# A change to a kernel

A Trainium2 kernel in raw Bass. Each change is traced through the code before it is run; then its result is given, and at the end why.

## The inputs

From the reference program:

~~~python
kernel_name = 'mk_hybrid_d1_jaxref_r8_0e1078'
~~~

The reference program's inputs, by name, type and shape:

~~~text
L0_attn_a_x: float32 [16, 256, 128]
L0_attn_a_Wqkv: float32 [384, 128]
L0_attn_a_bqkv: float32 [384]
L0_attn_a_Wproj: float32 [128, 128]
L0_attn_a_bproj: float32 [128]
L0_attn_a_qn_w: float32 [8]
L0_attn_a_kn_w: float32 [8]
L0_attn_b_Wq: float32 [128, 128]
L0_attn_b_Wk: float32 [128, 128]
L0_attn_b_Wv: float32 [128, 128]
L0_attn_b_Wo: float32 [128, 128]
L0_attn_b_lambda_q1: float32 [8]
L0_attn_b_lambda_k1: float32 [8]
L0_attn_b_lambda_q2: float32 [8]
L0_attn_b_lambda_k2: float32 [8]
L0_ffn_gate_w: float32 [8, 128]
L0_ffn_w1: float32 [8, 128, 128]
L0_ffn_w2: float32 [8, 128, 128]
L0_ffn_w3: float32 [8, 128, 128]
L0_ffn_w1s: float32 [1, 128, 128]
L0_ffn_w2s: float32 [1, 128, 128]
L0_ffn_w3s: float32 [1, 128, 128]
~~~

## The kernel

This version passes the check below. Parts that the changes do not touch are left out, as marked.

~~~python
from contextlib import ExitStack
import numpy as np
import concourse.bass as bass
from concourse import mybir
F32 = mybir.dt.float32
F32R = mybir.dt.float32r
I32 = mybir.dt.int32
U32 = mybir.dt.uint32
ALU = mybir.AluOpType
ACT = mybir.ActivationFunctionType
AX = mybir.AxisListType
P = 128
# ... lines 13 to 21 left out
E = 8
NCH, CH = 8, 512
UNITS = 16
class Events:
# ... lines 26 to 34 left out
    def upto(self, n, j=None):
        value = (n * self.per + (self.per if j is None else j)).at
        return max(value, 0) if isinstance(value, int) else value
class Step:
# ... lines 39 to 47 left out
    def at(self):
# ... lines 49 to 55 left out
def setup(nc, ctx, g, d):
    x_view = d["x"].rearrange("b (c p) d -> p (b c) d", p=P)
    small_loads = [
# ... lines 59 to 64 left out
        (g.identity[:], d["identity"]),
# ... lines 66 to 70 left out
    late_loads = [
# ... lines 72 to 75 left out
        (g.select_raw[:], d["select"]),
        (g.w2[:, 0:E, :], d["w2"].rearrange("e p n -> p e n")),
        (g.w2[:, E, :], d["w2s"][0]),
        (g.iota[:], d["iota"]),
        (g.gate[:], d["gate_wT"]),
# ... lines 81 to 100 left out
    with nc.Block() as block:
# ... lines 102 to 119 left out
        def _(act):
# ... lines 121 to 123 left out
            act.activation(g.rstd[0][:], g.rstd[0][:], ACT.Sqrt).then_inc(dev_ready, 1)
# ... lines 125 to 127 left out
        def _(dve):
# ... lines 129 to 141 left out
            dve.tensor_scalar(g.rstd[0][:], mv[:, :, 1], LN_EPS, None, ALU.add).then_inc(var_ready, 1)
# ... lines 143 to 146 left out
            dve.tensor_reduce(tiny[:, 0:2], tiny[:, 24:40].rearrange("p (a b) -> p a b", a=2),
                              AX.X, ALU.add).then_inc(dots_ready, 1)
# ... lines 149 to 155 left out
            step(dve.tensor_scalar(g.minus_lam[:], tiny[:, 4:5], -LAMBDA_INIT, None, ALU.add))
            dve.wait_ge(dev_ready, 1)
            step(dve.reciprocal(g.rstd[0][:], g.rstd[0][:]))
STAGE_A = {"norm": 3, "xb": 3, "xt": 2, "qkv": 2, "xt_sb": 2, "qkv_sb": 2, "square": 2, "sums": 2, "newton": 2,
           "operands": 2, "lo": 2, "v": 1, "kt": 1, "qp": 1, "kt_sb": 1, "qp_sb": 1, "otr": -1, "atr": -1, "pj": -1,
           "tokens": -1, "at_sb": -1, "residual": -1, "rstd": -1}
AT_A = {
# ... lines 163 to 165 left out
    "residual": (11,), "newton": (6,), "lo": (9,), "xb": (29,), "rstd": (14,),
}
def attention_a(nc, ctx, g, psum):
# ... lines 169 to 171 left out
    mean, rstd = g.mean[0], g.rstd[0]
    mean_next, rstd_next = g.mean[1], g.rstd[1]
    wqkv, wout = g.wqkv_a, g.wproj
    X2 = g.x[:, :, :].rearrange("p (n c) d -> p n (c d)", c=2)
    def ev(name, per):
        return Events(ctx, nc, f"a_{name}", per)
# ... lines 178 to 181 left out
    probs, ot, an, at = g.s_probs, g.s_ot, g.s_an, g.s_at
# ... lines 183 to 186 left out
    S = [bank(i) for i in range(4)]
    PV = bank(4)[:, 0:SEQ]
    QK, XB, OB = bank(5), bank(6), bank(7)
    xn_sb, xt_mm, xt_sb = ev("xn_sb", 2), ev("xt_mm", 1), ev("xt_sb", 1)
    xb_sb = ev("xb_sb", 1)
    qkv_mm, qkv_sb, v_sb = ev("qkv_mm", 2), ev("qkv_sb", 2), ev("v_sb", 1)
    sq_sb, ss_sb, seed, newton = ev("sq_sb", 1), ev("ss_sb", 1), ev("seed", 4), ev("newton", 12)
    qh_sb, hi_sb, lo_sb = ev("qh_sb", 2), ev("hi_sb", 2), ev("lo_sb", 2)
    kt_mm, kt_sb, qp_mm, qp_sb = ev("kt_mm", 2), ev("kt_sb", 2), ev("qp_mm", 2), ev("qp_sb", 2)
    s_mm, ex_sb, pv_mm, ot_sb = ev("s_mm", HEADS), ev("ex_sb", NEX), ev("pv_mm", 4), ev("ot_sb", 4)
    otr_mm, otr_used = ev("otr_mm", 2), ev("otr_used", 2)
    rs_sb = ev("rs_sb", 2)
    atr_mm, at_sb, pj_mm, x_sb = ev("atr_mm", 1), ev("at_sb", 1), ev("pj_mm", 1), ev("x_sb", 1)
    bn_sb, mv_sb, vare_sb, rstd_sb = ev("bn_sb", 1), ev("mv_sb", 1), ev("vare_sb", 1), ev("rstd_sb", 1)
    w_hi_sb = ev("w_hi_sb", 2)
# ... lines 202 to 204 left out
    def tensor(pe):
        def turn(dst, src):
            for q in range(4):
                ins = pe.transpose(dst[:, q * P:(q + 1) * P], src[:, q * P:(q + 1) * P], g.identity[:])
            return ins
        def body(n, k, part=range(HEADS)):
# ... lines 211 to 250 left out
            def x_turn(m, km):
                pe.wait_ge(xn_sb.sem, xn_sb.upto(m))
                pe.wait_ge(qkv_sb.sem, qkv_sb.upto(m - 1))
                for c in range(2):
                    ins = pe.transpose(XB[:, c * P:(c + 1) * P], xn[:, km % 2, c, :], g.identity[:])
# ... lines 256 to 261 left out
            def o_turn(m, km, c):
                pe.wait_ge(ot_sb.sem, ot_sb.upto(m))
                pe.wait_ge(x_sb.sem, x_sb.upto(m - 1))
                pe.wait_ge(otr_used.sem, otr_used.upto(m, c))
                for q in range(4):
                    ins = pe.transpose(OB[:, q * P:(q + 1) * P], ot[:, km % 2, q, c * P:(c + 1) * P],
                                       g.identity[:])
                ins.then_inc(otr_mm.sem, 1)
            def a_turn(m, km):
                pe.wait_ge(otr_used.sem, otr_used.upto(m))
                for c in range(2):
                    ins = pe.transpose(OB[:, c * P:(c + 1) * P], an[:, c, :], g.identity[:])
                ins.then_inc(atr_mm.sem, 1)
            def out_project(m, km):
                pe.wait_ge(at_sb.sem, at_sb.upto(m))
                for c in range(2):
                    ins = pe.matmul(OB[:, c * P:(c + 1) * P], at[:, c * P:(c + 1) * P], wout[:],
# ... lines 279 to 305 left out
    def scalar(act):
        def four(ap):
            return ap.rearrange("p (q t) -> p q t", q=4)
        def body(n, k, part=range(HEADS)):
# ... lines 310 to 320 left out
            for h in part:
                if att and h % EH == EH - 1:
                    exps(h)
                for c in range(2):
                    for off in due("kt_sb", c, h, k):
                        m, km = n + off, k + off
                        act.wait_ge(kt_mm.sem, kt_mm.upto(m, c + 1))
                        act.activation(kt[:, km % 2, :, c * P:(c + 1) * P], four(QK),
                                       ACT.Copy).then_inc(kt_sb.sem, 1)
                for off in due("xt_sb", 0, h, k):
# ... lines 331 to 333 left out
                    act.activation(xt[:], XB[:, 0:SEQ], ACT.Copy).then_inc(xt_sb.sem, 1)
# ... lines 335 to 340 left out
                for off in due("at_sb", 0, h, k):
                    m, km = n + off, k + off
                    act.wait_ge(atr_mm.sem, atr_mm.upto(m))
                    act.activation(at[:], OB[:, 0:SEQ], ACT.Copy).then_inc(at_sb.sem, 1)
        return body
    def gpsimd(pool):
        def body(n, k, part=range(HEADS)):
# ... lines 348 to 352 left out
            for h in part:
                for off in due("xb", 0, h, k):
                    m = n + off
                    pool.wait_ge(xn_sb.sem, xn_sb.upto(m))
                    pool.tensor_tensor(X2[:, m.at, :].rearrange("p (c d) -> p c d", c=2),
                                       X2[:, m.at, :].rearrange("p (c d) -> p c d", c=2),
                                       bc(g.bproj[:].unsqueeze(1), [P, 2, DIM]), ALU.add).then_inc(xb_sb.sem, 1)
                for off in due("newton", 0, h, k):
# ... lines 361 to 363 left out
                    for _ in range(3):
                        for o, u, w, op in ((yt, y, y, ALU.mult), (yt, yt, vh, ALU.mult),
                                            (yt, yt, g.three_halves, ALU.add), (y, y, yt, ALU.mult)):
# ... lines 367 to 378 left out
                for off in due("rstd", 0, h, k):
                    m = n + off
                    pool.wait_ge(vare_sb.sem, vare_sb.upto(m))
                    pool.tensor_tensor(rstd_next[:, :].rearrange("p (n c) -> p n c", c=2)[:, m.at, :],
                                       g.s_vare[:], g.minus_half[:, 0:2], ALU.pow).then_inc(rstd_sb.sem, 1)
        return body
    def vector(dve):
        def body(n, k, part=range(HEADS)):
            att, out = 0 <= k < NSEQ, 0 <= k - 1 < NSEQ
            def normalise(m, km):
                dve.wait_ge(xt_mm.sem, xt_mm.upto(m - 2))
                for c in range(2):
                    dve.tensor_scalar(xn[:, km % 2, c, :], g.x[:, ((m) * 2 + c).at, :],
                                      pair_of(mean, m, c), pair_of(rstd, m, c),
# ... lines 393 to 413 left out
            def first_guess(m):
# ... lines 415 to 417 left out
                dve.tensor_reduce(ss[:], sq[:].rearrange("p (h d) -> p h d", d=HD),
                                  AX.X, ALU.add).then_inc(ss_sb.sem, 1)
                dve.wait_ge(ss_sb.sem, ss_sb.upto(m))
                dve.tensor_scalar(g.s_v[:], ss[:], 1.0 / HD, RMS_EPS_A, ALU.mult, ALU.add
# ... lines 422 to 427 left out
                dve.tensor_scalar(y[:].bitcast(I32), g.s_i[:], -1.0, float(0x5F3759DF),
                                  ALU.mult, ALU.add).then_inc(seed.sem, 1)
# ... lines 430 to 438 left out
            def residual(m):
                dve.wait_ge(pj_mm.sem, pj_mm.upto(m))
                dve.wait_ge(xb_sb.sem, xb_sb.upto(m))
                dve.tensor_tensor(X2[:, (m).at, :], OB[:, 0:SEQ], X2[:, (m).at, :],
                                  ALU.add).then_inc(x_sb.sem, 1)
                dve.wait_ge(x_sb.sem, x_sb.upto(m))
                dve.wait_ge(rstd_sb.sem, rstd_sb.upto(m - 1))
                dve.memset(g.s_pad[:, 3:4], 0.0)
                for c in range(2):
                    ins = dve.bn_stats(g.s_bn[:, c, :], g.x[:, (m * 2 + c).at, :])
# ... lines 449 to 455 left out
                dve.tensor_scalar(g.s_vare[:], g.s_mv[:, 0:2, 1], LN_EPS, None, ALU.add).then_inc(vare_sb.sem, 1)
                dve.tensor_copy(mean_next[:, :].rearrange("p (n c) -> p n c", c=2)[:, (m).at, :],
# ... lines 458 to 463 left out
            if k == 12:
# ... lines 465 to 467 left out
                dve.tensor_copy(g.select[:], g.select_raw[:])
            for h in part:
# ... lines 470 to 478 left out
                for c in range(2):
                    for off in due("tokens", c, h, k):
                        tokens(n + off, k + off, c)
                    for off in due("qkv_sb", c, h, k):
# ... lines 483 to 486 left out
                        dve.tensor_tensor(qkv[:, km % 2, :, c, :],
                                          XB[:, 0:3 * P].rearrange("p (a d) -> p a d", a=3),
                                          g.bqkv[:].rearrange("p (a d) -> p a d", a=3),
                                          ALU.add).then_inc(qkv_sb.sem, 1)
# ... lines 491 to 503 left out
                for off in due("residual", 0, h, k):
                    residual(n + off)
# ... lines 506 to 510 left out
def pair_of(ap, n, c):
    return ap[:, :].rearrange("p (n c) -> p n c", c=2)[:, n.at, c:c + 1]
STAGE_B = {"norm": 4, "xt": 3, "qkv": 3, "rot": 3, "sum": 2, "split": 2, "lo": 2, "kt": 2, "qp": 2, "max": 2, "v": 1,
           "qf": 1, "otr": -1, "tokens": -1, "sq2": -1, "mean": -1, "pow": -1, "head": -1, "atr": -1, "pj": -1,
           "residual": -1, "rstd": -1}
AT_B = {
# ... lines 517 to 519 left out
    "pj": (14,), "residual": (15,), "rstd": (15,),
}
PAIRS = HEADS // 2
def attention_b(nc, ctx, g, psum, before):
    VW = 16
    mean, rstd = g.mean[2], g.rstd[2]
    mean_next, rstd_next = g.mean[3], g.rstd[3]
    wqkv, wout = g.wqkv_b, g.wo
    X2 = g.x[:, :, :].rearrange("p (n c) d -> p n (c d)", c=2)
    def ev(name, per):
        return Events(ctx, nc, f"b_{name}", per)
# ... lines 531 to 534 left out
    probs, ot, an, at = g.s_probs, g.s_ot, g.s_an, g.s_at
# ... lines 536 to 539 left out
    M, S = psum[:, 1024:2048], psum[:, 2048:3072]
    filled = ev("filled", 1)
    xn_sb, xt_mm, xt_sb = ev("xn_sb", 2), ev("xt_mm", 1), ev("xt_sb", 1)
    qkv_mm, qkv_sb, v_sb = ev("qkv_mm", 2), ev("qkv_sb", 2), ev("v_sb", 1)
    rot, qh_sb, hi_sb, lo_sb = ev("rot", 2), ev("qh_sb", 1), ev("hi_sb", 2), ev("lo_sb", 2)
    kt_mm, kt_sb, qp_mm, qp_sb = ev("kt_mm", 2), ev("kt_sb", 2), ev("qp_mm", 2), ev("qp_sb", 2)
    mx_mm, mx_sb, qf_mm, qf_sb = ev("mx_mm", PAIRS), ev("mx_sb", PAIRS), ev("qf_mm", 2), ev("qf_sb", 2)
    s_mm, ex_sb, pv_mm, ot_sb = ev("s_mm", PAIRS), ev("ex_sb", PAIRS), ev("pv_mm", 4), ev("ot_sb", 4)
    otr_mm, otr_used = ev("otr_mm", 2), ev("otr_used", 2)
    rs_sb, a2_sb = ev("rs_sb", 4), ev("a2_sb", 2)
    sq2_sb, ms_sb, var_sb, inv2_sb = ev("sq2_sb", 1), ev("ms_sb", 1), ev("var_sb", 1), ev("inv2_sb", 1)
    an_sb, atr_mm, at_sb, pj_mm, x_sb = ev("an_sb", 1), ev("atr_mm", 1), ev("at_sb", 1), ev("pj_mm", 1), ev("x_sb", 1)
    bn_sb, mv_sb, vare_sb, rstd_sb = ev("bn_sb", 1), ev("mv_sb", 1), ev("vare_sb", 1), ev("rstd_sb", 1)
# ... lines 553 to 557 left out
    def tensor(pe):
        def turn(src, p):
            for q in range(2):
                for c in range(2):
                    ins = pe.transpose(QK[:, (2 * q + c) * P:(2 * q + c + 1) * P],
                                       src[:, c, (2 * p + q) * P:(2 * p + q + 1) * P], g.identity[:])
            return ins
        def body(n, k, part=range(HEADS)):
# ... lines 566 to 578 left out
            def max_waits(m, km, i):
                if km == 0 and i == 0:
                    pe.wait_ge(before.h_sb.sem, before.h_sb.upto(Step(None, 0, NCH - 1)))
# ... lines 582 to 603 left out
            def k_turn(m, km, p):
                if p == 1:
                    pe.wait_ge(qp_sb.sem, qp_sb.upto(m))
                else:
# ... lines 608 to 610 left out
                    else:
                        pe.wait_ge(before.xe_sb.sem, before.xe_sb.upto(Step(None, 0, NCH - 1)))
# ... lines 613 to 631 left out
            def x_turn(m, km):
                pe.wait_ge(xn_sb.sem, xn_sb.upto(m))
                if km == 0:
                    pe.wait_ge(before.st_sb.sem, before.st_sb.upto(Step(None, 0, NCH - 1)))
                else:
                    pe.wait_ge(qkv_sb.sem, qkv_sb.upto(m - 1))
                for c in range(2):
                    ins = pe.transpose(XB[:, c * P:(c + 1) * P], xn[:, km % 2, c, :], g.identity[:])
# ... lines 640 to 647 left out
            def o_turn(m, km, c):
                pe.wait_ge(ot_sb.sem, ot_sb.upto(m))
                pe.wait_ge(x_sb.sem, x_sb.upto(m - 1))
                pe.wait_ge(otr_used.sem, otr_used.upto(m, c))
                for q in range(4):
                    ins = pe.transpose(OB[:, q * P:(q + 1) * P], ot[:, km % 2, q, c * P:(c + 1) * P],
                                       g.identity[:])
                ins.then_inc(otr_mm.sem, 1)
            def a_turn(m, km):
                pe.wait_ge(otr_used.sem, otr_used.upto(m))
                pe.wait_ge(an_sb.sem, an_sb.upto(m))
                for c in range(2):
                    ins = pe.transpose(OB[:, c * P:(c + 1) * P], an[:, c, :], g.identity[:])
                ins.then_inc(atr_mm.sem, 1)
            def out_project(m, km):
                pe.wait_ge(at_sb.sem, at_sb.upto(m))
                for c in range(2):
                    ins = pe.matmul(OB[:, c * P:(c + 1) * P], at[:, c * P:(c + 1) * P], wout[:],
# ... lines 666 to 706 left out
    def scalar(act):
        def body(n, k, part=range(HEADS)):
# ... lines 709 to 717 left out
            def o_keep(m, km, q):
# ... lines 719 to 721 left out
                act.activation(ot[:, km % 2, q, :], PV, ACT.Copy).then_inc(ot_sb.sem, 1)
            for h in part:
# ... lines 724 to 730 left out
                for p in range(2):
                    for off in due("qf", p, h, k):
                        m, km = n + off, k + off
                        act.wait_ge(qf_mm.sem, qf_mm.upto(m, p + 1))
                        act.activation(half(qt[:, km % 2], p), QK, ACT.Copy).then_inc(qf_sb.sem, 1)
                    for off in due("kt", p, h, k):
                        m, km = n + off, k + off
                        act.wait_ge(kt_mm.sem, kt_mm.upto(m, p + 1))
                        act.activation(half(kt[:, km % 2], p), QK, ACT.Copy).then_inc(kt_sb.sem, 1)
                    for off in due("qp", p, h, k):
# ... lines 741 to 743 left out
                        act.activation(half(qp, p), QK, ACT.Copy).then_inc(qp_sb.sem, 1)
                for off in due("xt", 0, h, k):
# ... lines 746 to 748 left out
                    act.activation(xt[:], XB[:, 0:SEQ], ACT.Copy).then_inc(xt_sb.sem, 1)
                for c in range(2):
                    for off in due("qkv", c, h, k):
# ... lines 752 to 755 left out
                        act.activation(qkv[:, km % 2, :, c, :],
                                       XB[:, 0:3 * P].rearrange("p (a d) -> p a d", a=3),
                                       ACT.Copy).then_inc(qkv_sb.sem, 1)
                for off in due("v", 0, h, k):
# ... lines 760 to 762 left out
                    act.activation(v1[:, km % 2, :, 0:8, 0:VW],
                                   qkv[:, km % 2, 2, :, :].rearrange("p c (h d) -> p c h d", d=VW),
                                   ACT.Copy).then_inc(v_sb.sem, 1)
                for off in due("atr", 0, h, k):
                    m, km = n + off, k + off
                    act.wait_ge(atr_mm.sem, atr_mm.upto(m))
                    act.activation(at[:], OB[:, 0:SEQ], ACT.Copy).then_inc(at_sb.sem, 1)
        return body
    def gpsimd(pool):
        def body(n, k, part=range(HEADS)):
            for h in part:
                for off in due("sum", 0, h, k):
# ... lines 775 to 777 left out
                    pool.tensor_tensor(qh[:].rearrange("p a d -> p (a d)"), g.s_rot[:, 0, :],
                                       g.s_rot[:, 1, :], ALU.add).then_inc(qh_sb.sem, 1)
# ... lines 780 to 806 left out
                for off in due("rstd", 0, h, k):
                    m = n + off
                    pool.wait_ge(vare_sb.sem, vare_sb.upto(m))
                    pool.tensor_tensor(rstd_next[:, :].rearrange("p (n c) -> p n c", c=2)[:, m.at, :],
                                       g.s_vare[:], g.minus_half[:, 0:2], ALU.pow).then_inc(rstd_sb.sem, 1)
        return body
    def vector(dve):
        def body(n, k, part=range(HEADS)):
# ... lines 815 to 826 left out
            def normalise(m, km):
# ... lines 828 to 830 left out
                for c in range(2):
                    dve.tensor_scalar(xn[:, km % 2, c, :], g.x[:, ((m) * 2 + c).at, :],
                                      pair_of(mean, m, c), pair_of(rstd, m, c),
# ... lines 834 to 844 left out
            def tokens(m, c):
# ... lines 846 to 858 left out
                dve.tensor_tensor(a2[:, c, :].rearrange("p (h d) -> p h d", d=VW),
                                  t4[:, :, 0, :], t4[:, :, 1, :], ALU.add).then_inc(a2_sb.sem, 1)
            def mean_square(m):
                dve.wait_ge(sq2_sb.sem, sq2_sb.upto(m))
                dve.tensor_reduce(g.s_ms2[:], g.s_sq2[:].rearrange("p (h d) -> p h d", d=16),
                                  AX.X, ALU.add).then_inc(ms_sb.sem, 1)
# ... lines 865 to 867 left out
                dve.tensor_scalar(g.s_var2[:], g.s_ms2[:], f / 16, f * RMS_EPS_B,
                                  ALU.mult, ALU.add).then_inc(var_sb.sem, 1)
# ... lines 870 to 875 left out
            def residual(m):
                dve.wait_ge(pj_mm.sem, pj_mm.upto(m))
                dve.tensor_tensor(X2[:, (m).at, :], OB[:, 0:SEQ], X2[:, (m).at, :],
                                  ALU.add).then_inc(x_sb.sem, 1)
                dve.wait_ge(x_sb.sem, x_sb.upto(m))
                dve.wait_ge(rstd_sb.sem, rstd_sb.upto(m - 1))
                dve.memset(g.s_pad[:, 3:4], 0.0)
                for c in range(2):
                    ins = dve.bn_stats(g.s_bn[:, c, :], g.x[:, (m * 2 + c).at, :])
                ins.then_inc(bn_sb.sem, 1)
                dve.wait_ge(bn_sb.sem, bn_sb.upto(m))
                dve.memset(g.s_pad[:, 3:4], 0.0)
                for c in range(2):
                    ins = dve.bn_aggr(g.s_mv[:, c, :], g.s_bn[:, c, :])
                ins.then_inc(mv_sb.sem, 1)
                dve.wait_ge(mv_sb.sem, mv_sb.upto(m))
                dve.tensor_scalar(g.s_vare[:], g.s_mv[:, 0:2, 1], LN_EPS, None, ALU.add).then_inc(vare_sb.sem, 1)
                dve.tensor_copy(mean_next[:, :].rearrange("p (n c) -> p n c", c=2)[:, (m).at, :],
                                g.s_mv[:, 0:2, 0])
            for h in part:
                if k == -3 and h == 0:
                    normalise(n + 3, 0)
                for i in range(PAIRS):
                    for off in due("max", i, h, k):
                        maxima(n + off, k + off, i)
                for off in due("norm", 0, h, k):
                    normalise(n + off, k + off)
                for i in (1, 0):
                    for off in due("split", i, h, k):
                        split(n + off, k + off, i)
                for c in range(2):
                    for off in due("tokens", c, h, k):
                        tokens(n + off, c)
                for off in due("mean", 0, h, k):
                    mean_square(n + off)
                for off in due("head", 0, h, k):
                    head_norm(n + off)
                for off in due("residual", 0, h, k):
                    residual(n + off)
        return body
    layer = Shared()
    layer.tensor, layer.scalar, layer.gpsimd, layer.vector = tensor, scalar, gpsimd, vector
    layer.ex_sb, layer.qkv_sb, layer.qf_sb, layer.mx_sb, layer.ot_sb = ex_sb, qkv_sb, qf_sb, mx_sb, ot_sb
    layer.rstd_sb = rstd_sb
    return layer
LOW_ON_DVE = (2, 5, 6, 7)
BESIDE = {-3: (0, 0, 0, 0, 1, 1, 1, 2, 2, 2, 3, 3, 3, 4, 4, 4),
          -2: (4, 5, 5, 5, 6, 6, 6, 6, 7, 7, 7, 8, 8, 8, 8, 8)}
# ... lines 924 to 930 stand in the diff
    mean, rstd = (g.mean[1], g.rstd[1]) if first else (g.mean[3], g.rstd[3])
    mean_next, rstd_next = g.mean[2], g.rstd[2]
    X4 = g.x[:, :, :].rearrange("p (n c) d -> p n (c d)", c=4)
    xn, xt, st, ssp = g.f_xn, g.f_xt, g.f_st, g.f_ss
    xe, xe_hi, xe_lo = g.f_xe, g.f_xe_hi, g.f_xe_lo
    T, SB = psum[:, 0:512], psum[:, 512:1024]
    H1 = [psum[:, 1024:1536], psum[:, 1536:2048]]
    H3 = [psum[:, 2048:2560], psum[:, 2560:3072]]
    Y = [psum[:, 3072:3584], psum[:, 3584:4096]]
    NE = E + 1
    last = Step(None, 0, NSEQ - 1)
    PIECES = 4
    def ev(name, per):
        return Events(ctx, nc, f"{tag}_{name}", per)
    xn_sb, xt_mm, xt_sb, lg_mm, lg_sb = ev("xn_sb", 4), ev("xt_mm", 1), ev("xt_sb", 1), ev("lg_mm", 1), ev("lg_sb", 1)
    top_sb, idx_sb, ix_sb, sh_sb, pw_sb = ev("top_sb", 1), ev("idx_sb", 1), ev("ix_sb", 1), ev("sh_sb", 1), ev("pw_sb", PIECES)
    gs_sb, m_sb, sc_sb, hi_sb, lo_sb = ev("gs_sb", 2), ev("m_sb", 3), ev("sc_sb", 2), ev("hi_sb", 1), ev("lo_sb", 1)
    st_mm, st_sb = ev("st_mm", 1), ev("st_sb", 1)
# ... lines 949 to 955 stand in the diff
        if e + by < NE:
            return [(n, k, e + by)] if 0 <= k < NCH else []
        return [(n + 1, k + 1, e + by - NE)] if 0 <= k + 1 < NCH else []
    def ring(e):
        return e % 4 if e < E else 4
    def low_of(e):
        on_dve = e in LOW_ON_DVE
        return (xe_lo_dve if on_dve else xe_lo_pool,
                sum((x in LOW_ON_DVE) == on_dve for x in range(e + 1)))
    def tensor(pe):
        def body(n, k, part=range(E + 1)):
            run, gate = 0 <= k < NCH, 0 <= k + 1 < NCH
            def spread(m, km, e):
                if e == 0:
                    pe.wait_ge(st_sb.sem, st_sb.upto(m))
                    pe.wait_ge(xe_sb.sem, xe_sb.upto(m - 1))
                else:
                    pe.wait_ge(xe_sb.sem, xe_sb.upto(m, e))
                pe.matmul(SB, g.select[:, e, :], st[:, km % 2, :],
                          start=True, stop=True).then_inc(sb_mm.sem, 1)
            def thrice(dst, w_hi, w_lo, x_hi, x_lo):
                pe.matmul(dst, w_hi, x_hi, start=True, stop=False)
                pe.matmul(dst, w_lo, x_hi, start=False, stop=False)
                return pe.matmul(dst, w_hi, x_lo, start=False, stop=True)
            def up(m, km, e):
                if k == -1:
                    pe.wait_ge(before.ot_sb.sem, before.ot_sb.upto(last))
                low, j = low_of(e)
                pe.wait_ge(low.sem, low.upto(m, j))
                x_hi, x_lo = xe_hi[:, ring(e), :], xe_lo[:, ring(e), :]
                q = (e + km) % 2
                if e >= 2:
                    pe.wait_ge(g_sb.sem, g_sb.upto(m, e - 1))
                elif km > 0:
                    pe.wait_ge(g_sb.sem, g_sb.upto(m - 1, 8 + e))
                thrice(H1[q], g.w1_hi[:, e, :], g.w1_lo[:, e, :], x_hi, x_lo).then_inc(h1_mm.sem, 1)
                if e >= 2:
                    pe.wait_ge(h_sb.sem, h_sb.upto(m, e - 1))
                elif km > 0:
                    pe.wait_ge(h_sb.sem, h_sb.upto(m - 1, 8 + e))
                thrice(H3[q], g.w3_hi[:, e, :], g.w3_lo[:, e, :], x_hi, x_lo).then_inc(h3_mm.sem, 1)
# ... lines 997 to 1009 stand in the diff
                    pe.wait_ge(before.qkv_sb.sem, before.qkv_sb.upto(last))
                    if not first:
                        pe.wait_ge(before.qf_sb.sem, before.qf_sb.upto(last))
                        pe.wait_ge(before.mx_sb.sem, before.mx_sb.upto(last))
                pe.wait_ge(xn_sb.sem, xn_sb.upto(n + 1))
                pe.wait_ge(st_sb.sem, st_sb.upto(n))
                for t in range(4):
                    ins = pe.transpose(T[:, t * P:(t + 1) * P], xn[:, t, :], g.identity[:])
                ins.then_inc(xt_mm.sem, 1)
            def logits():
                pe.wait_ge(xt_sb.sem, xt_sb.upto(n + 1))
                for t in range(4):
                    ins = pe.matmul(T[:, t * E:(t + 1) * E], xt[:, (k + 1) % 2, t * P:(t + 1) * P], g.gate[:],
                                    start=True, stop=True)
# ... lines 1024 to 1029 stand in the diff
            for e in part:
                for m, km, next_e in ahead(n, k, e, 1):
                    up(m, km, next_e)
                for m, km, next_e in ahead(n, k, e, 3):
                    if next_e not in (0, E):
                        spread(m, km, next_e)
                if gate and e == FF["x_turn"]:
                    x_turn()
                if gate and e == FF["logits"]:
# ... lines 1039 to 1044 stand in the diff
                    if next_e == 0:
                        spread(m, km, next_e)
        return body
    def scalar(act):
        def body(n, k, part=range(E + 1)):
            run, gate = 0 <= k < NCH, 0 <= k + 1 < NCH
            def silu(m, km, e):
                act.wait_ge(h1_mm.sem, h1_mm.upto(m, e + 1))
                if e >= 2:
                    act.wait_ge(h_sb.sem, h_sb.upto(m, e - 1))
                elif km > 0:
                    act.wait_ge(h_sb.sem, h_sb.upto(m - 1, 8 + e))
                q = (e + km) % 2
                act.activation(g.f_g[:, q, :], H1[q], ACT.Silu).then_inc(g_sb.sem, 1)
            def high(m, km, e):
                if e < E:
                    act.wait_ge(xe_sb.sem, xe_sb.upto(m, e + 1))
                    src = xe[:, e % 2, :]
                else:
                    act.wait_ge(xt_sb.sem, xt_sb.upto(m))
                    src = xt[:, km % 2, :]
                if 4 <= e < E:
                    act.wait_ge(h3_mm.sem, h3_mm.upto(m, e - 3))
                elif km > 0:
                    act.wait_ge(h3_mm.sem, h3_mm.upto(m - 1, e + 5 if e < E else NE))
                act.activation(xe_hi[:, ring(e), :], src, ACT.Copy).then_inc(xe_hi_sb.sem, 1)
            for e in part:
                for m, km, next_e in ahead(n, k, e, 1):
                    silu(m, km, next_e)
                if k == -1 and e == FF["best"]:
                    act.wait_ge(sh_sb.sem, sh_sb.upto(n + 1))
                    act.activation(g.f_p[:], g.f_sh[:], ACT.Exp).then_inc(pw_sb.sem, PIECES)
# ... lines 1077 to 1082 stand in the diff
                    act.wait_ge(xt_mm.sem, xt_mm.upto(n + 1))
                    if k > 0:
                        act.wait_ge(xe_lo_pool.sem, xe_lo_pool.upto(n - 1))
                    act.activation(xt[:, (k + 1) % 2, :], T, ACT.Copy).then_inc(xt_sb.sem, 1)
        return body
    def gpsimd(pool):
        def body(n, k, part=range(E + 1)):
            gate = 0 <= k + 1 < NCH
            def low(m, km, e):
                src = xe[:, e % 2, :] if e < E else xt[:, km % 2, :]
                pool.wait_ge(xe_hi_sb.sem, xe_hi_sb.upto(m, e + 1))
                pool.tensor_tensor(xe_lo[:, ring(e), :], src, xe_hi[:, ring(e), :],
                                   ALU.subtract).then_inc(xe_lo_pool.sem, 1)
            for e in part:
                for i in range(PIECES):
                    if gate and k >= 0 and e == FF["pow"][i]:
                        if i == 0:
                            pool.wait_ge(sh_sb.sem, sh_sb.upto(n + 1))
                        w = 4 * E // PIECES
                        pool.tensor_tensor(g.f_p[:, i * w:(i + 1) * w], g.euler[:, 0:w],
                                           g.f_sh[:, i * w:(i + 1) * w], ALU.pow).then_inc(pw_sb.sem, 1)
                for m, km, next_e in ahead(n, k, e, 3):
                    if next_e not in LOW_ON_DVE:
                        low(m, km, next_e)
                if first and 0 <= k - 1 < NCH and e == FF["rstd"]:
                    pool.wait_ge(vare_sb.sem, vare_sb.upto(n - 1))
                    pool.tensor_tensor(
                        rstd_next[:, :].rearrange("p (n c) -> p n c", c=4)[:, (n - 1).at, :], g.f_vare[:],
                        g.minus_half[:, 0:4], ALU.pow).then_inc(rstd_sb.sem, 1)
        return body
    def vector(dve):
        def body(n, k, part=range(E + 1)):
            run, gate = 0 <= k < NCH, 0 <= k + 1 < NCH
            def scale(m, km, e):
                dve.wait_ge(sb_mm.sem, sb_mm.upto(m, e + 1))
                if e >= 2:
                    low, j = low_of(e - 2)
                    dve.wait_ge(low.sem, low.upto(m, j))
                elif km > 0:
                    low, j = low_of(e + 6)
                    dve.wait_ge(low.sem, low.upto(m - 1, j))
                dve.tensor_tensor(xe[:, e % 2, :], SB, xt[:, km % 2, :], ALU.mult).then_inc(xe_sb.sem, 1)
            def low_part(e):
                dve.wait_ge(xe_hi_sb.sem, xe_hi_sb.upto(n, e + 1))
                dve.tensor_tensor(xe_lo[:, ring(e), :], xe[:, e % 2, :], xe_hi[:, ring(e), :],
                                  ALU.subtract).then_inc(xe_lo_dve.sem, 1)
            def hidden(m, km, e):
                dve.wait_ge(g_sb.sem, g_sb.upto(m, e + 1))
                dve.wait_ge(h3_mm.sem, h3_mm.upto(m, e + 1))
                if e >= 2:
                    dve.wait_ge(y_mm.sem, y_mm.upto(m, e - 1))
                elif km > 0:
                    dve.wait_ge(y_mm.sem, y_mm.upto(m - 1, 8 + e))
                q = (e + km) % 2
                dve.tensor_tensor(g.f_h[:, q, :], H3[q], g.f_g[:, q, :], ALU.mult).then_inc(h_sb.sem, 1)
            def normalise(m):
# ... lines 1139 to 1141 left out
                for c in range(4):
                    dve.tensor_scalar(
                        xn[:, c, :], g.x[:, (m * 4 + c).at, :],
                        mean[:, :].rearrange("p (n c) -> p n c", c=4)[:, m.at, c:c + 1],
                        rstd[:, :].rearrange("p (n c) -> p n c", c=4)[:, m.at, c:c + 1],
                        ALU.subtract, ALU.mult).then_inc(xn_sb.sem, 1)
            def best():
                dve.wait_ge(lg_mm.sem, lg_mm.upto(n + 1))
                dve.tensor_copy(g.f_lg[:], T[:, 0:4 * E]).then_inc(lg_sb.sem, 1)
                dve.wait_ge(lg_sb.sem, lg_sb.upto(n + 1))
                dve.memset(g.s_pad[:, 0:1], 0.0)
                for t in range(4):
                    ins = dve.max(g.f_top[:, t, :], g.f_lg[:, t * E:(t + 1) * E])
                ins.then_inc(top_sb.sem, 1)
                dve.wait_ge(top_sb.sem, top_sb.upto(n + 1))
                dve.memset(g.s_pad[:, 1:2], 0.0)
                for t in range(4):
                    ins = dve.max_index(g.f_idx[:, t, :], g.f_top[:, t, :], g.f_lg[:, t * E:(t + 1) * E])
                ins.then_inc(idx_sb.sem, 1)
                l3 = g.f_lg[:].rearrange("p (t e) -> p t e", e=E)
                dve.tensor_tensor(g.f_sh[:].rearrange("p (t e) -> p t e", e=E), l3,
                                             bc(g.f_top[:, :, 0:1], [P, 4, E]), ALU.subtract).then_inc(sh_sb.sem, 1)
                dve.wait_ge(idx_sb.sem, idx_sb.upto(n + 1))
                dve.tensor_copy(g.f_ix[:], g.f_idx[:, :, 0:2]).then_inc(ix_sb.sem, 1)
                dve.wait_ge(ix_sb.sem, ix_sb.upto(n + 1))
                for j in range(2):
                    dve.tensor_tensor(g.f_m[:, j, :, :], bc(g.iota[:].unsqueeze(1), [P, 4, E]),
                                                bc(g.f_ix[:, :, j:j + 1], [P, 4, E]), ALU.is_equal).then_inc(m_sb.sem, 1)
                dve.wait_ge(m_sb.sem, m_sb.upto(n + 1, 2))
                dve.tensor_tensor(g.f_m[:, 0, :, :], g.f_m[:, 0, :, :], g.f_m[:, 1, :, :], ALU.add).then_inc(m_sb.sem, 1)
            def gates():
                dve.wait_ge(pw_sb.sem, pw_sb.upto(n + 1))
                p3 = g.f_p[:].rearrange("p (t e) -> p t e", e=E)
                dve.tensor_reduce(g.f_sum[:], p3, AX.X, ALU.add).then_inc(gs_sb.sem, 1)
                dve.wait_ge(gs_sb.sem, gs_sb.upto(n + 1, 1))
                dve.reciprocal(g.f_rs[:], g.f_sum[:]).then_inc(gs_sb.sem, 1)
                dve.wait_ge(m_sb.sem, m_sb.upto(n + 1))
                dve.tensor_tensor(g.f_m[:, 1, :, :], p3, g.f_m[:, 0, :, :], ALU.mult).then_inc(sc_sb.sem, 1)
                dve.wait_ge(gs_sb.sem, gs_sb.upto(n + 1))
                dve.wait_ge(sc_sb.sem, sc_sb.upto(n + 1, 1))
                dve.tensor_tensor(g.f_m[:, 0, :, :], g.f_m[:, 1, :, :],
                                             bc(g.f_rs[:].unsqueeze(2), [P, 4, E]), ALU.mult).then_inc(sc_sb.sem, 1)
                dve.wait_ge(sc_sb.sem, sc_sb.upto(n + 1))
                dve.wait_ge(st_mm.sem, st_mm.upto(n))
                dve.tensor_copy(ssp[:, :, 0:E].bitcast(F32R), g.f_m[:, 0, :, :]).then_inc(hi_sb.sem, 1)
# ... lines 1187 to 1194 stand in the diff
                    dve.memset(g.s_pad[:, 3:4], 0.0)
                    for c in range(4):
                        ins = dve.bn_stats(g.f_bn[:, c, :], g.x[:, (n * 4 + c).at, :])
                    ins.then_inc(bn_sb.sem, 1)
                    dve.wait_ge(bn_sb.sem, bn_sb.upto(n))
                    dve.memset(g.s_pad[:, 3:4], 0.0)
                    for c in range(4):
                        ins = dve.bn_aggr(g.s_mv[:, c, :], g.f_bn[:, c, :])
                    ins.then_inc(mv_sb.sem, 1)
                    dve.wait_ge(mv_sb.sem, mv_sb.upto(n))
                    dve.tensor_scalar(g.f_vare[:], g.s_mv[:, :, 1], LN_EPS, None, ALU.add).then_inc(vare_sb.sem, 1)
                    dve.tensor_copy(mean_next[:, :].rearrange("p (n c) -> p n c", c=4)[:, n.at, :],
                                    g.s_mv[:, :, 0])
            for e in part:
                if k == -1 and e == 0:
                    normalise(n + 1)
                if k + 2 < NCH and e == FF["norm"]:
                    normalise(n + 2)
                if run and e + 2 in LOW_ON_DVE:
                    low_part(e + 2)
                for m, km, next_e in ahead(n, k, e, 1):
                    hidden(m, km, next_e)
                for m, km, next_e in ahead(n, k, e, 3):
                    if next_e < E:
                        scale(m, km, next_e)
                if gate and e == FF["best"]:
                    best()
                if gate and e == FF["gates"]:
                    gates()
                if 0 <= k - 1 < NCH and e == FF["residual"]:
                    residual(n - 1, k - 1)
        return body
    def sync(sp):
        view = out.rearrange("(n s) (c p) d -> n p (s c) d", s=2, p=P)
        with sp.Fori(0, NCH) as n:
            sp.wait_ge(x_sb.sem, x_sb.upto(Step(n, 1, 0)))
            sp.dma_start(view[n], g.x[:, :, :].rearrange("p (n c) d -> p n c d", c=4)[:, n, :, :]
                         ).then_inc(stored, 16)
        sp.wait_ge(stored, 16 * NCH)
    layer = Shared()
    layer.tensor, layer.scalar, layer.gpsimd, layer.vector, layer.sync = tensor, scalar, gpsimd, vector, sync
    layer.st_sb, layer.xe_sb, layer.h_sb, layer.rstd_sb = st_sb, xe_sb, h_sb, rstd_sb
    return layer
def attention_steps(eng, body, first, following):
# ... lines 1239 to 1256 left out
        body(Step(i, 2, 3), 3)
    body(Step(None, 0, 6), 6)
    for e in range(E + 1):
        body(Step(None, 0, 7), 7, (e,))
        for k in (-3, -2) if following else ():
            beside = tuple(h for h in range(HEADS) if BESIDE[k][h] == e)
            if beside:
                following(Step(None, 0, k), k, beside)
    body(Step(None, 0, 8), 8)
def program(nc, d, out):
    with ExitStack() as ctx:
        g = Shared()
        def sb(name, shape, dt=F32):
            return ctx.enter_context(nc.sbuf_tensor(name, shape, dt))
        g.x = sb("x", [P, NT, DIM])
        g.mean = [sb(f"mean{i}", [P, NT]) for i in range(4)]
        g.s_mv = sb("s_mv", [P, 4, 2])
        g.rstd = [sb(f"rstd{i}", [P, NT]) for i in range(4)]
        g.identity = sb("identity", [P, P])
        g.wqkv_a, g.wqkv_b = sb("wqkv_a", [P, 3 * P]), sb("wqkv_b", [P, 3 * P])
        g.bqkv, g.bproj = sb("bqkv", [P, 3 * P]), sb("bproj", [P, DIM])
        g.qk_w, g.qk_scale = sb("qk_w", [P, 2, HD]), sb("qk_scale", [P, DIM])
        g.minus_bound, g.minus_lam = sb("minus_bound", [P, 1]), sb("minus_lam", [P, 1])
        g.wproj, g.wo = sb("wproj", [P, DIM]), sb("wo", [P, DIM])
        g.lam_in = sb("lam_in", [P, 4, HD])
        g.select_raw, g.select = sb("select_raw", [P, E, P]), sb("select", [P, E, P], F32R)
        g.iota, g.gate = sb("iota", [P, E]), sb("gate", [P, E])
        g.w1, g.w3, g.w2 = (sb(x, [P, E + 1, P]) for x in ("w1", "w3", "w2"))
        g.w1_hi, g.w1_lo, g.w3_hi, g.w3_lo = (sb(x, [P, E + 1, P], F32R) for x in ("w1_hi", "w1_lo", "w3_hi", "w3_lo"))
        g.rope_cos, g.rope_sin = sb("rope_cos", [P, 512]), sb("rope_sin", [P, 512])
        g.minus_half, g.three_halves = sb("minus_half", [P, 16]), sb("three_halves", [P, 64])
        g.euler = sb("euler", [P, 4 * E])
        g.s_xn, g.s_xt = sb("s_xn", [P, 2, 2, DIM]), sb("s_xt", [P, SEQ])
        g.s_qkv, g.s_qh = sb("s_qkv", [P, 2, 3, 2, P]), sb("s_qh", [P, 2, 256])
        g.s_qs, g.s_ks = sb("s_qs", [P, 2, 2, 512]), sb("s_ks", [P, 2, 2, 512])
        g.s_v1 = sb("s_v1", [P, 2, 2, HEADS, 32])
        g.s_kt, g.s_qt = sb("s_kt", [P, 2, 4, SEQ], F32R), sb("s_qt", [P, 2, 4, SEQ], F32R)
        g.s_qp = sb("s_qp", [P, 4, SEQ], F32R)
        g.s_probs = sb("s_probs", [P, 8, 2, SEQ])
        g.s_ot, g.s_an, g.s_at = sb("s_ot", [P, 2, 4, SEQ]), sb("s_an", [P, 2, DIM]), sb("s_at", [P, SEQ])
        g.s_sq, g.s_ss, g.s_vh = sb("s_sq", [P, 512]), sb("s_ss", [P, 64]), sb("s_vh", [P, 64])
        g.s_v, g.s_i, g.s_y, g.s_yt = sb("s_v", [P, 64]), sb("s_i", [P, 64], I32), sb("s_y", [P, 64]), sb("s_yt", [P, 64])
        g.s_rs, g.s_tv, g.s_a2 = sb("s_rs", [P, HEADS]), sb("s_tv", [P, 256]), sb("s_a2", [P, 2, DIM])
        g.s_rot, g.s_pad = sb("s_rot", [P, 2, 512]), sb("s_pad", [P, 4])
        g.s_sq2, g.s_ms2, g.s_var2, g.s_inv2 = (sb(x, [P, w]) for x, w in (
# ... lines 1302 to 1307 stand in the diff
        g.f_lg, g.f_sh, g.f_p = (sb(x, [P, 4 * E]) for x in ("f_lg", "f_sh", "f_p"))
        g.f_top, g.f_idx, g.f_ix = sb("f_top", [P, 4, E]), sb("f_idx", [P, 4, E], U32), sb("f_ix", [P, 4, 2])
        g.f_m, g.f_sum, g.f_rs = sb("f_m", [P, 2, 4, E]), sb("f_sum", [P, 4]), sb("f_rs", [P, 4])
        g.f_bn, g.f_vare = sb("f_bn", [P, 4, 6]), sb("f_vare", [P, 4])
        psum = ctx.enter_context(nc.psum_tensor("psum", [P, 4096], F32))
        setup(nc, ctx, g, d)
        a = attention_a(nc, ctx, g, psum)
        f = feed_forward(nc, ctx, g, "f", psum, a)
        b = attention_b(nc, ctx, g, psum, f)
        h = feed_forward(nc, ctx, g, "h", psum, b, out)
        for layer, following, first in ((a, f, -3), (b, h, -1)):
            with nc.Block() as block:
                @block.tensor
                def _(pe):
                    attention_steps(pe, layer.tensor(pe), first, following.tensor(pe))
                @block.scalar
                def _(act):
                    attention_steps(act, layer.scalar(act), first, following.scalar(act))
                @block.gpsimd
                def _(pool):
                    attention_steps(pool, layer.gpsimd(pool), first, following.gpsimd(pool))
                @block.vector
                def _(dve):
                    attention_steps(dve, layer.vector(dve), first, following.vector(dve))
            with nc.Block() as block:
                after = b if layer is a else None
                @block.tensor
                def _(pe):
                    feed_forward_steps(pe, following.tensor(pe), after and after.tensor(pe))
                @block.scalar
                def _(act):
                    feed_forward_steps(act, following.scalar(act), after and after.scalar(act))
                @block.gpsimd
                def _(pool):
                    feed_forward_steps(pool, following.gpsimd(pool), after and after.gpsimd(pool))
                @block.vector
                def _(dve):
                    feed_forward_steps(dve, following.vector(dve), after and after.vector(dve))
                if following is h:
                    @block.sync
                    def _(sp):
                        h.sync(sp)
def constants():
    identity = np.eye(P, dtype=np.float32)
# ... lines 1352 to 1364 left out
        both = np.stack([f * scale * HD ** -0.5, f / scale])
        both = np.tile(both.reshape(2, 2, P, 1, HD), (1, 1, 1, HEADS, 1))
        return np.ascontiguousarray(both.transpose(2, 0, 1, 3, 4).reshape(P, 512).astype(np.float32))
    return {"identity": identity, "select": select, "iota": iota,
            "rope_cos": table(np.cos(freqs)), "rope_sin": table(np.sin(freqs) * sign)}
def kernel(**inputs):
# ... lines 1371 to 1374 left out
    arrays = {"x": get("L0_attn_a_x"),
              "Wqkv_aT": get("L0_attn_a_Wqkv").T, "WprojT": get("L0_attn_a_Wproj").T,
              "bqkv": get("L0_attn_a_bqkv"), "bproj": get("L0_attn_a_bproj"),
              "qn_w": get("L0_attn_a_qn_w"), "kn_w": get("L0_attn_a_kn_w"),
              "Wqkv_bT": np.concatenate([get(f"L0_attn_b_{w}").T for w in ("Wq", "Wk", "Wv")], axis=1),
              "WoT": get("L0_attn_b_Wo").T,
              "gate_wT": get("L0_ffn_gate_w").T}
    for w in ("lambda_q1", "lambda_k1", "lambda_q2", "lambda_k2"):
        arrays[w] = get(f"L0_attn_b_{w}")
    for w in ("w1", "w2", "w3", "w1s", "w2s", "w3s"):
# ... lines 1385 to 1396 left out
~~~

## The check

Each version is built for the chip and then run in the instruction-level simulator with its race detector on. The run must end, and the outputs must be finite and agree with the reference within bounds. A version can fail by a data race, a semaphore race, a deadlock, NaN or inf, wrong values, a read of memory that it has not written, or a refusal by the build. The simulator fills memory that was never written with NaN and refuses most reads of bytes that still belong to an earlier tile. The race detector takes semaphore waits and drains, with what follows from them, as order. Queue order serves between TensorE's matmuls and transposes, except in the row-tile case below; on another engine it does not order a compute instruction's write after an earlier compute instruction's read, whatever the distance. It also counts as data races, when nothing orders them, two engines on one PSUM bank and 32-partition quadrant, reads included; two matmuls from different row tiles of one tiling mode into one bank and quadrant; and two Pool instructions in which different Q7 cores both read or both write the same 16 partitions, the cores being counted from each operand's start partition. A wait on an engine's compute instruction covers its earlier compute instructions. Most reads of SBUF or PSUM bytes last written under another tensor's name are refused, padding included.

## Change 1, to the kernel above

~~~diff
--- before.py
+++ after.py
@@ -924,7 +924,7 @@
 SLOT_AT = (0, 2, 3, 6, 9, 9, 12, 14, 15)
 FF = {
     "norm": 8, "x_turn": 0, "xt_sb": 0, "logits": 1, "best": 1, "pow": (2, 2, 2, 2), "gates": 5, "s_turn": 6,
-    "st_sb": 6, "residual": 0, "rstd": 0,
+    "st_sb": 6, "y_keep": 0, "y_turn": 3, "residual": 3, "rstd": 3,
 }
 def feed_forward(nc, ctx, g, tag, psum, before, out=None):
     first = tag == "f"
@@ -949,7 +949,7 @@
     sb_mm, xe_sb, xe_hi_sb = ev("sb_mm", E), ev("xe_sb", E), ev("xe_hi_sb", NE)
     xe_lo_pool, xe_lo_dve = ev("xe_lo_pool", NE - len(LOW_ON_DVE)), ev("xe_lo_dve", len(LOW_ON_DVE))
     h1_mm, h3_mm, g_sb, h_sb = ev("h1_mm", NE), ev("h3_mm", NE), ev("g_sb", NE), ev("h_sb", NE)
-    y_mm, x_sb = ev("y_mm", NE), ev("x_sb", 1)
+    y_mm, yk_sb, yt_mm, x_sb = ev("y_mm", NE), ev("yk_sb", 1), ev("yt_mm", 1), ev("x_sb", 1)
     bn_sb, mv_sb, vare_sb, rstd_sb = ev("bn_sb", 1), ev("mv_sb", 1), ev("vare_sb", 1), ev("rstd_sb", 1)
     stored = ctx.enter_context(nc.semaphore(f"{tag}_stored"))
     def ahead(n, k, e, by):
@@ -997,13 +997,18 @@
             def down(e):
                 pe.wait_ge(h_sb.sem, h_sb.upto(n, e + 1))
                 if e == 0:
+                    pe.wait_ge(yk_sb.sem, yk_sb.upto(n - 2))
+                pe.matmul(Y[k % 2], g.w2[:, e, :], g.f_h[:, (e + k) % 2, :],
+                          start=(e == 0), stop=(e == NE - 1)).then_inc(y_mm.sem, 1)
+            def y_turn():
+                pe.wait_ge(yk_sb.sem, yk_sb.upto(n - 1))
+                if gate:
+                    pe.wait_ge(lg_sb.sem, lg_sb.upto(n + 1))
+                else:
                     pe.wait_ge(x_sb.sem, x_sb.upto(n - 2))
-                q = (e + k) % 2
                 for t in range(4):
-                    ins = pe.matmul(Y[k % 2][:, t * P:(t + 1) * P], g.f_h[:, q, t * P:(t + 1) * P],
-                                    g.w2[:, e, :], start=(e == 0 and t == 0), stop=(e == NE - 1 and t == 3),
-                                    skip_group_check=True)
-                ins.then_inc(y_mm.sem, 1)
+                    ins = pe.transpose(T[:, t * P:(t + 1) * P], g.f_y[:, t * P:(t + 1) * P], g.identity[:])
+                ins.then_inc(yt_mm.sem, 1)
             def x_turn():
                 if k == -1:
                     pe.wait_ge(before.ex_sb.sem, before.ex_sb.upto(last))
@@ -1024,6 +1029,7 @@
                 ins.then_inc(lg_mm.sem, 1)
             def s_turn():
                 pe.wait_ge(lo_sb.sem, lo_sb.upto(n + 1))
+                pe.wait_ge(x_sb.sem, x_sb.upto(n - 1))
                 for t in range(4):
                     ins = pe.transpose(T[:, t * P:(t + 1) * P], ssp[:, t, :], g.identity[:])
                 ins.then_inc(st_mm.sem, 1)
@@ -1039,6 +1045,8 @@
                     logits()
                 if gate and e == FF["s_turn"]:
                     s_turn()
+                if 0 <= k - 1 < NCH and e == FF["y_turn"]:
+                    y_turn()
                 if run:
                     down(e)
                 for m, km, next_e in ahead(n, k, e, 3):
@@ -1077,6 +1085,10 @@
                 if gate and e == FF["st_sb"]:
                     act.wait_ge(st_mm.sem, st_mm.upto(n + 1))
                     act.activation(st[:, (k + 1) % 2, :], T, ACT.Copy).then_inc(st_sb.sem, 1)
+                if 0 <= k - 1 < NCH and e == FF["y_keep"]:
+                    act.wait_ge(y_mm.sem, y_mm.upto(n - 1))
+                    act.wait_ge(yt_mm.sem, yt_mm.upto(n - 2))
+                    act.activation(g.f_y, Y[(k - 1) % 2], ACT.Copy).then_inc(yk_sb.sem, 1)
                 for m, km, next_e in ahead(n, k, e, 3):
                     high(m, km, next_e)
                 if gate and e == FF["xt_sb"]:
@@ -1187,8 +1199,8 @@
                 dve.wait_ge(hi_sb.sem, hi_sb.upto(n + 1))
                 dve.tensor_tensor(ssp[:, :, E:2 * E], g.f_m[:, 0, :, :], ssp[:, :, 0:E], ALU.subtract).then_inc(lo_sb.sem, 1)
             def residual(n, k):
-                dve.wait_ge(y_mm.sem, y_mm.upto(n))
-                dve.tensor_tensor(X4[:, n.at, :], Y[k % 2], X4[:, n.at, :], ALU.add).then_inc(x_sb.sem, 1)
+                dve.wait_ge(yt_mm.sem, yt_mm.upto(n))
+                dve.tensor_tensor(X4[:, n.at, :], T, X4[:, n.at, :], ALU.add).then_inc(x_sb.sem, 1)
                 if first:
                     dve.wait_ge(x_sb.sem, x_sb.upto(n))
                     dve.wait_ge(rstd_sb.sem, rstd_sb.upto(n - 1))
@@ -1302,6 +1314,7 @@
             ("s_sq2", 256), ("s_ms2", 16), ("s_var2", 16), ("s_inv2", 16)))
         g.s_bn, g.s_vare = sb("s_bn", [P, 2, 6]), sb("s_vare", [P, 2])
         g.f_xn, g.f_xt = sb("f_xn", [P, 4, DIM]), sb("f_xt", [P, 2, CH])
+        g.f_y = g.select_raw[:, 0:4, :].rearrange("p e n -> p (e n)")
         g.f_ss, g.f_st = sb("f_ss", [P, 4, P]), sb("f_st", [P, 2, CH], F32R)
         g.f_xe, g.f_g, g.f_h = (sb(x, [P, 2, CH]) for x in ("f_xe", "f_g", "f_h"))
         g.f_xe_hi, g.f_xe_lo = sb("f_xe_hi", [P, 5, CH], F32R), sb("f_xe_lo", [P, 5, CH], F32R)
~~~

### Trace

1. Hunks in order.
   - `FF`: adds `"y_keep": 0, "y_turn": 3` and moves `residual` and `rstd` from 0 to 3.
   - `ev`: adds semaphores `yk_sb` and `yt_mm`.
   - `down`: one matmul per expert, stationary `g.w2[:, e, :]`, moving `g.f_h`, into `Y[k % 2]`; the wait becomes `yk_sb.upto(n - 2)`.
   - New `y_turn`: four transposes of `g.f_y` into `T` (bank 0).
   - `s_turn`: adds a wait on `x_sb.upto(n - 1)`.
   - PE calls `y_turn` at e=3.
   - ACT: new `y_keep` copies `Y[(k - 1) % 2]` to `g.f_y`.
   - `residual`: waits `yt_mm` and reads `T` instead of `Y`.
   - `g.f_y` is a view of `g.select_raw[:, 0:4, :]`.

2. Operands. `w2[:, e, :]` is [128 hidden, 128 dims] and `f_h` is [128 hidden, 512 tokens], so Y becomes [dims, 512 tokens]: 2048 bytes, exactly one bank. Each transpose turns 128 tokens back, so T[:, t*P:(t+1)*P] is [tokens, dims], matching `X4`. Start at e=0 clears the bank once and e=8 ends the group. All is fp32; ACT may read PSUM and write SBUF. The values agree with the old layout.

3. Who owns the bytes of `f_y`? The tensor name stays `select_raw`. Its visible reader is `dve.tensor_copy(g.select[:], g.select_raw[:])` at attention k == 12, in attention a's block. The first `y_keep` is at feed-forward k=1, in a later `nc.Block`. `y_keep` writes all 512 columns before `y_turn` reads them, since `y_turn` waits `yk_sb.upto(n - 1)`. Reuse is held by `yt_mm.upto(n - 2)`. No space is added.

4. Y banks. At k=4, `down(0)` overwrites Y[0], which held chunk 2; chunk 2 was read by `y_keep` at k=3. The wait `yk_sb.upto(2)` covers it. At k=0 and 1 there is no earlier chunk. Closed by that wait.

5. Bank 0 in the steady state, k=4. `x_turn` (chunk 5) waits `st_sb(4)`, ACT copies it, `logits` waits `xt_sb(5)`, and DVE copies the logits with `lg_sb`. `y_turn` (chunk 3) waits `lg_sb(5)`, DVE `residual` waits `yt_mm(3)`, `s_turn` waits `x_sb(3)`, ACT copies with `st_sb(5)`, and the next `x_turn` waits `st_sb(5)`. Each hand-over is covered.

6. Deadlock? On PE at e=3, `up(4)` and `spread(6)` precede `y_turn`; it needs `yk_sb` (ACT at e=0) and `lg_sb` (DVE at e=1). ACT `y_keep` needs `y_mm` of the previous step, which finished at its e=8. DVE at e=3 runs `hidden(4)` and `scale(6)` before `residual`, and their producers precede `y_turn` on PE. `s_turn` at e=6 needs `x_sb` from DVE e=3. Pool `rstd` at e=3 waits `vare_sb`, and `residual` waits only for the previous chunk's `rstd_sb`. No cycle appears.

7. The tail without a gate. At k=7 `y_turn` takes the `else` wait `x_sb.upto(5)`. The last feed-forward occupant of T was the `s_turn` of chunk 7, read by ACT at k=6, e=6; `yk_sb(6)` is a later ACT increment, so it covers that read. At k=8, `yk_sb(7)` and `x_sb(6)` serve the same way.

8. Does anyone else use bank 0 at k=7? The step routine runs `body(Step(None, 0, 7), 7, (e,))` and then `following(Step(None, 0, k), k, beside)` for attention b at k=-3 and -2. `BESIDE[-3]` gives h 0-3 at e=0, 4-6 at e=1, 7-9 at e=2, 10-12 at e=3, 13-15 at e=4. With `"xt": 3` and `"qkv": 3`, sequence 0 gets its x_turn and qkv work at k=-3. The definition of `XB` in `attention_b` is left out, but its x_turn for km == 0 waits `before.st_sb` at chunk 7, the last ACT read of T before this change; QK likewise waits `xe_sb` (the reader of SB, bank 1), and M waits `h_sb`. XB on bank 0 fits all of these.

9. What orders the new T traffic of k=7 against XB of sequence 0? `y_turn` for chunk 6 writes T at PE e=3. Its waits are `yk_sb(6)`, incremented by ACT at e=0 before any of the beside reads, and `x_sb(5)`, older still. Neither names attention b's `xt_sb` or `qkv_sb`. In the other direction x_turn at km == 0 waits only `xn_sb(0)` and `st_sb(7)`, not `x_sb`; the layer does not export `x_sb` at all.

10. Do indirect waits close it? Before `y_turn`, `up(4)` waits `g_sb.upto(m, 3)`, the silu of expert 2, issued by ACT in its e=1 body; low(4) rests on high(4), also in the e=1 body. ACT beside work of e=0 (h 0-3) is therefore covered, while that of e=1 and e=2 (h 4-9) is not. If the qkv evacuations by `act.activation(qkv[...], XB[:, 0:3 * P]...)` fall at h 4-9, PE writes bank 0 while ACT may read it. If they fall at h >= 10, x_turn or the qkv matmuls can write XB while DVE `residual` reads T, or `y_turn` lands between an XB write and its read. Only a schedule finishing x_turn, xt_sb and both qkv halves inside h 0-3 escapes. The exact h values sit in the left-out `AT_B` lines. The Trainium skill's PSUM page says two engines on one bank and quadrant at once raise a collision, reads included.

11. k=8: `y_turn` waits `yk_sb(7)`, incremented by ACT after all its beside reads, so sequence 1's XB reads are covered. The gap is at k=7 alone, in layer f; layer h has no following layer there.

12. Weighing. Arithmetic, Y reuse, `f_y` ownership and the gated steady state hold. The one open access is bank 0 at k=7, where T gained a writer and a DVE reader after `st_sb`, while the neighbouring attention still takes `st_sb` as the end of T. The forecast is a data race on that bank, subject to the unseen positions; clobbered values would only follow it.

Verdict before the run: it fails with a data race (chance of passing: 20 in 100).

### Result

The version failed with a data race.

~~~text
PsumBankConflict: PSUM bank conflict (core 0): DVE READ(psum) and the earlier PE WRITE(psum) both use PSUM bank 0, partitions 0-31, and nothing orders them: the earlier instruction is PE instruction #2202 and engine DVE is only synchronized with PE instructions through #2200.
Prior Instruction I-3918 :  PE Matmult wait:S[b_qkv_sb]>=1 out=[dt.float32@psum_set:[[4096, 128], [1, 384]]] in=[dt.float32@wqkv_b_set:[[384, 128], [1, 384]], dt.float32@s_xt_set+128:[[256, 128], [1, 128]]] start_tensor_calc=True stop_tensor_calc=True tile_size=(128, 128) tile_position=(0, 0)  update:S[b_qkv_mm]++1
Current Instruction I-5663 : DVE TensorTensor wait:S[f_yt_mm]>=7 out=[dt.float32@x_set+3072:[[4096, 128], [1, 512]]] in=[dt.float32@psum_set:[[4096, 128], [1, 512]], dt.float32@x_set+3072:[[4096, 128], [1, 512]]] op=AluOpType.add  update:S[f_x_sb]++1
~~~

## Trying a fix

Steps 9 and 10 found this: PE #2202, `b_qkv_mm` for sequence 0, writes bank 0 while DVE, ordered through #2200 by `f_yt_mm`>=7, reads chunk 6 there. The returned Y needs a bank attention b leaves alone: its own Y bank, empty after `y_keep`, held until `x_sb`.

~~~diff
--- before.py
+++ after.py
@@ -998,5 +998,5 @@
                 pe.wait_ge(h_sb.sem, h_sb.upto(n, e + 1))
                 if e == 0:
-                    pe.wait_ge(yk_sb.sem, yk_sb.upto(n - 2))
+                    pe.wait_ge(x_sb.sem, x_sb.upto(n - 2))
                 pe.matmul(Y[k % 2], g.w2[:, e, :], g.f_h[:, (e + k) % 2, :],
                           start=(e == 0), stop=(e == NE - 1)).then_inc(y_mm.sem, 1)
@@ -1008,5 +1008,6 @@
                     pe.wait_ge(x_sb.sem, x_sb.upto(n - 2))
                 for t in range(4):
-                    ins = pe.transpose(T[:, t * P:(t + 1) * P], g.f_y[:, t * P:(t + 1) * P], g.identity[:])
+                    ins = pe.transpose(Y[(k - 1) % 2][:, t * P:(t + 1) * P], g.f_y[:, t * P:(t + 1) * P],
+                                       g.identity[:])
                 ins.then_inc(yt_mm.sem, 1)
             def x_turn():
@@ -1201,5 +1202,5 @@
             def residual(n, k):
                 dve.wait_ge(yt_mm.sem, yt_mm.upto(n))
-                dve.tensor_tensor(X4[:, n.at, :], T, X4[:, n.at, :], ALU.add).then_inc(x_sb.sem, 1)
+                dve.tensor_tensor(X4[:, n.at, :], Y[k % 2], X4[:, n.at, :], ALU.add).then_inc(x_sb.sem, 1)
                 if first:
                     dve.wait_ge(x_sb.sem, x_sb.upto(n))
~~~

Bank 0 returns to its old traffic, for which `st_sb` is a true end. In the Y bank, `yk_sb` orders the transposes after the ACT read, `yt_mm` orders the residual, and `x_sb.upto(n - 2)` orders the next `down(0)`; that residual was issued one step earlier, so no cycle appears. Existing waits stay and add no new dependency. The remaining risk is a left-out use of banks 6 or 7 beside k=7, or another hidden fault; both look unlikely. Chance of passing: 90 in 100.

The patched version passed the check.

The run confirms that the bank 0 conflict is gone, and the check met no second fault; the patched version was not run on a chip. It cures the fault. That attention b leaves banks 6 and 7 alone beside k=7 rested partly on left-out lines. The forecast's "Existing waits stay" is false of `down`, where `x_sb` replaces `yk_sb`. The `lg_sb` and `x_sb` waits in `y_turn` and `s_turn` no longer guard anything there: spare order.

## Why change 1 failed

Deciding rule: two engines on one bank and quadrant need an order, from the message and the PSUM skill page. Before the change `residual` read `Y[k % 2]`, and T's last use in layer f ended at `st_sb`, which b's `x_turn` awaits for km == 0. That page reports a hardware error and wrong data for overlap, and here the matmul can also replace unread values, so a chip is exposed; not run.

The trace in hindsight. The forecast was right. Steps 8 and 9 decided it, and the message settles the unseen position: the second qkv half is issued after `y_turn`. Step 10 is false in "that of e=1 and e=2 (h 4-9) is not". Before `y_turn`, `spread(6)` waits `xe_sb.upto(m, 6)`, so `scale(5)` in DVE's e=2 body; `hidden(3)` stands before it and waits for `silu(3)` in ACT's e=2 body, after the e=1 beside work. Only h 7-9 stays open. Hence "inside h 0-3 escapes" is false too; for `y_turn` against the ACT reads the bound is h 0-6. Steps 8 and 10 rested on left-out lines for XB's bank and the `AT_B` positions; the message confirms the bank.

To carry over. When a change puts a later use on a PSUM bank, check every other user of that bank that may run beside it, here the next layer in the last trips: its hand-over wait may still name the old last reader, here `st_sb`.
